# A change to a kernel

A Trainium2 kernel in Tile. Each change is traced through the code before it is run; then its result is given, and at the end why.

## The inputs

From the reference program:

~~~python
kernel_name = 'mk_recurrent_d1_jaxref_r4_34a3f0'
~~~

The reference program's inputs, by name, type and shape:

~~~text
L0_attn_x: float32 [4, 2048, 256]
L0_attn_Wq: float32 [256, 256]
L0_attn_bq: float32 [256]
L0_attn_Wk: float32 [256, 256]
L0_attn_bk: float32 [256]
L0_attn_Wv: float32 [256, 256]
L0_attn_bv: float32 [256]
L0_attn_gamma: float32 [1]
L0_ffn_w_gate: float32 [704, 256]
L0_ffn_w_up: float32 [704, 256]
L0_ffn_w_down: float32 [256, 704]
~~~

## The kernel

This version passes the check below.

~~~python
from contextlib import ExitStack
import concourse.bass as bass
import concourse.tile as tile
from concourse import mybir
from concourse.masks import make_identity
from concourse._compat import with_exitstack
F32 = mybir.dt.float32
BF16 = mybir.dt.bfloat16
F16 = mybir.dt.float16
AF = mybir.ActivationFunctionType
ALU = mybir.AluOpType
AX = mybir.AxisListType
LN_EPS = 1e-5
ATT_EPS = 1e-6
MIN_SCALE = 1e-12
BLK = 16
F16_EXPONENT = 0x7C00
DOWN = 1.0 - 3 * 2.0**-24
@with_exitstack
def kernel_body(
    ctx: ExitStack,
    tc: tile.TileContext,
    x: bass.AP,
    wq: bass.AP,
    bq: bass.AP,
    wk: bass.AP,
    bk: bass.AP,
    wv: bass.AP,
    bv: bass.AP,
    gamma: bass.AP,
    w_gate: bass.AP,
    w_up: bass.AP,
    w_down: bass.AP,
    out: bass.AP,
):
    nc = tc.nc
    B, C, L = x.shape
    FF = w_gate.shape[0]
    P = 128
    T = 2
    GT = T * P
    NG = C // GT
    N = B * NG
    KC = L // P
    NB = FF // 64
    HF = T * FF
    NIC = HF // P
    CB = P // BLK
    NS = NIC + T * L // P
    I32 = mybir.dt.int32
    U16 = mybir.dt.uint16
    ctx.enter_context(tc.manual_schedule())
    const = ctx.enter_context(tc.tile_pool(name="const", bufs=1))
    small = ctx.enter_context(tc.tile_pool(name="small", bufs=3))
    tok = ctx.enter_context(tc.tile_pool(name="tok", bufs=1))
    alg = ctx.enter_context(tc.tile_pool(name="alg", bufs=1))
    ps_tp = ctx.enter_context(tc.tile_pool(name="ps_tp", bufs=2, space=bass.MemoryType.PSUM))
    ps_gu = ctx.enter_context(tc.tile_pool(name="ps_gu", bufs=2, space=bass.MemoryType.PSUM))
    ps_od = ctx.enter_context(tc.tile_pool(name="ps_od", bufs=2, space=bass.MemoryType.PSUM))
    dram = ctx.enter_context(tc.tile_pool(name="dram", bufs=2, space=bass.MemoryType.DRAM))
    ps_at = ctx.enter_context(tc.tile_pool(name="ps_at", bufs=1, space=bass.MemoryType.PSUM))
    ps_gr = ctx.enter_context(tc.tile_pool(name="ps_gr", bufs=1, space=bass.MemoryType.PSUM))
    def group_of(t: bass.AP, n: int) -> bass.AP:
        b, g = divmod(n, NG)
        return t[b, g * GT : (g + 1) * GT, :].rearrange("(p t) d -> p t d", t=T)
    x_sb = {}
    def load_x(n: int):
        if n < N:
            xt = tok.tile([P, T, L], F32, tag="x", name=f"x_{n}", bufs=6)
            nc.sync.dma_start(xt, group_of(x, n))
            x_sb[n] = xt
    x_last = {}
    def reload_x(n: int):
        if 0 <= n < N:
            x_last[n] = tok.tile([P, T, L], F32, tag="xl", name=f"xl_{n}", bufs=3)
            nc.sync.dma_start(x_last[n], group_of(x, n))
    chunks = [(j0, min(4, NB - j0)) for j0 in range(0, NB, 4)]
    wgu_n = []
    load_x(0)
    for j0, nb in chunks:
        if j0 == 4:
            for n in range(1, 4):
                load_x(n)
        w = tok.tile([P, HF], F32, tag="h", name=f"wgu_n{j0}", bufs=4)
        rows = slice(j0 * 64, (j0 + nb) * 64)
        for p0, part, queue in ((0, w_gate, nc.scalar), (64, w_up, nc.sync)):
            queue.dma_start(
                w[p0 : p0 + 64, 0 : nb * L].rearrange("p (j k) -> p j k", k=L),
                part[rows, :].rearrange("(j p) k -> p j k", p=64),
            )
        wgu_n.append(w)
    wqk_n = const.tile([P, 2, KC, L], F32, tag="wqk_n", name="wqk_n")
    nc.sync.dma_start(wqk_n[:, 0], wq.rearrange("(t p) k -> p t k", p=P))
    nc.sync.dma_start(wqk_n[:, 1], wk.rearrange("(t p) k -> p t k", p=P))
    wv_sb = const.tile([P, KC, L + 2], F32, tag="wv", name="wv_sb")
    for i in range(2):
        o = i * (P + 1)
        nc.sync.dma_start(
            wv_sb[:, :, o : o + P], wv[:, i * P : (i + 1) * P].rearrange("(t p) k -> p t k", p=P)
        )
    bqk_col = const.tile([P, 2 * KC], F32, tag="bqk", name="bqk_col")
    nc.sync.dma_start(bqk_col[:, 0:KC], bq.rearrange("(c p) -> p c", p=P))
    nc.sync.dma_start(bqk_col[:, KC:], bk.rearrange("(c p) -> p c", p=P))
    nc.sync.dma_start(wv_sb[:, :, P], bv.rearrange("(c p) -> p c", p=P))
    gam = const.tile([P, 1], F32, tag="gam", name="gam")
    nc.sync.dma_start(gam, gamma.partition_broadcast(P))
    load_x(4)
    load_x(5)
    load_x(6)
    ident = const.tile([P, P], F32, tag="ident", name="ident")
    make_identity(nc, ident)
    nc.gpsimd.memset(wv_sb[:, :, L + 1 : L + 2], 1.0)
    xns = []
    for i in range(5):
        xn = const.tile([P, T, L + 1], F32, tag=f"xn{i}", name=f"xn{i}")
        nc.gpsimd.memset(xn[:, :, L : L + 1], 1.0)
        xns.append(xn)
    nc.scalar.activation(small.tile([P, 1], F32, tag="warm", name="warm"), ident[:, 0:1], AF.Silu)
    def largest(sc: bass.AP, src: bass.AP):
        nc.vector.tensor_reduce(
            sc, src.rearrange("p a (n k) -> p a n k", k=BLK), AX.X, ALU.max, apply_absolute_value=True
        )
    def inverse(sc: bass.AP, nm: str, turned=None) -> bass.AP:
        n = sc.shape[1]
        tag = "invw" if turned is None else "inv"
        inv = small.tile([P, NS * CB], F32, tag=tag, name=f"inv_{nm}", bufs=2)[:, 0:n]
        nc.vector.tensor_scalar(sc, sc, 1.0 / 6.0, MIN_SCALE, ALU.mult, ALU.max)
        if turned is None:
            nc.vector.reciprocal(inv, sc)
        else:
            nc.vector.reciprocal(inv.rearrange("p (g b) -> p g b", b=CB), turned)
        return inv
    def over(src: bass.AP, inv: bass.AP, F: int, kind: str, nm: str, sc=None):
        a = src.shape[1]
        most = T * L if kind == "x" else HF
        tag, bufs = {"x": ("yx", 2), "h": ("yh", 1), "w": ("hqt", 2)}[kind]
        y = tok.tile([P, most], F32, tag=tag, name=f"y_{nm}", bufs=bufs)[:, 0:F]
        nc.vector.scalar_tensor_tensor(
            y.rearrange("p (a n k) -> p a n k", a=a, k=BLK),
            src.rearrange("p a (n k) -> p a n k", k=BLK),
            DOWN,
            inv.rearrange("p (a n) -> p a n", a=a).unsqueeze(3).to_broadcast([P, a, F // a // BLK, BLK]),
            ALU.mult,
            ALU.mult,
        )
        return sc, y, F, kind, nm
    def scaled(src: bass.AP, F: int, kind: str, nm: str, multiplier=nc.vector):
        n, a = F // BLK, src.shape[1]
        most = T * L if kind == "x" else HF
        sc = small.tile([P, most // BLK], F32, tag="scx" if kind == "x" else "sch", name=f"sc_{nm}")[:, 0:n]
        largest(sc, src)
        inv = inverse(sc, nm)
        if multiplier is nc.vector:
            return over(src, inv, F, kind, nm, sc)
        nc.vector.tensor_scalar(inv, inv, DOWN, None, ALU.mult)
        y = tok.tile([P, most], F32, tag="hqt", name=f"y_{nm}", bufs=2)[:, 0:F]
        multiplier.tensor_tensor(
            y.rearrange("p (a n k) -> p a n k", a=a, k=BLK),
            src.rearrange("p a (n k) -> p a n k", k=BLK),
            inv.rearrange("p (a n) -> p a n", a=a).unsqueeze(3).to_broadcast([P, a, n // a, BLK]),
            ALU.mult,
        )
        return sc, y, F, kind, nm
    def short(state):
        sc, y, F, kind, nm = state
        most = T * L if kind == "x" else HF
        t = tok.tile([P, most], F16, tag="tx" if kind == "x" else "th", name=f"t_{nm}", bufs=2)[:, 0:F]
        upper = y.bitcast(BF16).rearrange("p (f two) -> p f two", two=2)[:, :, 1]
        nc.scalar.activation(t, upper, AF.Copy, scale=1.0 + 2.0**-9)
        return t
    def on_grid(state, t):
        sc, y, F, kind, nm = state
        most = T * L if kind == "x" else HF
        m = tok.tile([P, most], BF16, tag="mx" if kind == "x" else "mh", name=f"m_{nm}")[:, 0:F]
        nc.vector.tensor_scalar(m.bitcast(U16), t.bitcast(U16), F16_EXPONENT, None, ALU.bitwise_and)
        nc.vector.tensor_scalar(m, m.bitcast(F16), 1.0, 96.0, ALU.max, ALU.mult)
        q = t.bitcast(BF16)
        nc.vector.tensor_tensor(q, m, t, ALU.add)
        nc.vector.tensor_tensor(q, q, m, ALU.subtract)
        return q
    def rounded(state, t, multiplier=nc.vector) -> bass.AP:
        return rescaled(state, on_grid(state, t), multiplier)
    def rescaled(state, q, multiplier=nc.vector) -> bass.AP:
        sc, y, F, kind, nm = state
        multiplier.tensor_tensor(
            y.rearrange("p (n k) -> p n k", k=BLK),
            q.rearrange("p (n k) -> p n k", k=BLK),
            sc.unsqueeze(2).to_broadcast([P, F // BLK, BLK]),
            ALU.mult,
        )
        return y
    def inv_sqrt(dst: bass.AP, v: bass.AP, nm: str):
        first = inv_sqrt_first(v, nm)
        inv_sqrt_steps(dst, v, *first)
    def inv_sqrt_first(v: bass.AP, nm: str):
        shape = list(v.shape)
        y = small.tile(shape, F32, tag=f"isq_y{shape}", name=f"isq_y_{nm}")
        r = small.tile(shape, F32, tag=f"isq_r{shape}", name=f"isq_r_{nm}")
        nc.vector.tensor_scalar(y.bitcast(I32), v.bitcast(I32), 1, None, ALU.logical_shift_right)
        nc.vector.tensor_scalar(
            y.bitcast(I32), y.bitcast(I32), -1.0, float(0x5F3759DF), ALU.mult, ALU.add
        )
        return y, r
    def inv_sqrt_steps(dst: bass.AP, v: bass.AP, y: bass.AP, r: bass.AP):
        for i in range(3):
            nc.gpsimd.tensor_tensor(r, y, y, ALU.mult)
            nc.gpsimd.tensor_tensor(r, r, v, ALU.mult)
            nc.gpsimd.tensor_scalar(r, r, -0.5, 1.5, ALU.mult, ALU.add)
            nc.gpsimd.tensor_tensor(y if i < 2 else dst, y, r, ALU.mult)
    stats, xnt, xqt, hs, gates = {}, {}, {}, {}, {}
    grams, whole, ready = {}, {}, {}
    def statistics(*ns: int):
        ns = [n for n in ns if n < N]
        if not ns:
            return
        K = T * len(ns)
        mv = small.tile([P, 3 * T, 2], F32, tag="mv", name=f"mv_{ns[0]}")[:, 0:K, :]
        st = small.tile([P, 3 * T, 6], F32, tag="bn", name=f"bn_{ns[0]}", bufs=2)[:, 0:K, :]
        for i, n in enumerate(ns):
            for t in range(T):
                nc.vector.bn_stats(st[:, i * T + t, :], x_sb[n][:, t, :])
        for i in range(K):
            nc.vector.bn_aggr(mv[:, i, :], st[:, i, :])
        ve = small.tile([P, 3 * T], F32, tag="ve", name=f"ve_{ns[0]}", bufs=2)[:, 0:K]
        nc.vector.tensor_scalar(ve, mv[:, :, 1], LN_EPS, None, ALU.add)
        return ns, mv, ve, inv_sqrt_first(ve, f"ln{ns[0]}")
    def deviations(state):
        if state is None:
            return
        ns, mv, ve, first = state
        K = T * len(ns)
        rstd = small.tile([P, 3 * T], F32, tag="rstd", name=f"rstd_{ns[0]}")[:, 0:K]
        shift = small.tile([P, 3 * T], F32, tag="shift", name=f"shift_{ns[0]}")[:, 0:K]
        nc.gpsimd.tensor_scalar(shift, mv[:, :, 0], -1.0, None, ALU.mult)
        inv_sqrt_steps(rstd, ve, *first)
        nc.gpsimd.tensor_tensor(shift, shift, rstd, ALU.mult)
        for i, n in enumerate(ns):
            part = slice(i * T, (i + 1) * T)
            stats[n] = rstd[:, part], shift[:, part]
    def normalize(n: int):
        if n >= N:
            return
        rstd, shift = stats.pop(n)
        for t in range(T):
            nc.scalar.activation(
                xns[n % len(xns)][:, t, 0:L],
                x_sb[n][:, t, :],
                AF.Identity,
                scale=rstd[:, t : t + 1],
                bias=shift[:, t : t + 1],
            )
    def evict(dst: bass.AP, src: bass.AP):
        nc.scalar.copy(dst, src)
    def gram_step(n: int):
        if n >= N:
            return
        b, g = divmod(n, NG)
        if g == 0:
            grams[b] = ps_gr.tile([P, 512], F32, tag="gram", name=f"gram_{b}")
        xn = xns[n % len(xns)]
        for t in range(T):
            for c, o in ((0, 0), (1, L + 1)):
                nc.tensor.matmul(
                    grams[b][:, o : o + L + 1 - c * P],
                    xn[:, t, c * P : (c + 1) * P],
                    xn[:, t, c * P : L + 1],
                    start=(g == 0 and t == 0 and c == 0),
                    stop=(g == NG - 1 and t == T - 1),
                    skip_group_check=True,
                )
    def turn_xn(n: int):
        if n >= N:
            return
        xn = xns[n % len(xns)]
        tp = ps_tp.tile([P, 512], F32, tag="tp", name=f"tp_xn{n}")
        for c in range(KC):
            for t in range(T):
                o = c * GT + t * P
                nc.tensor.transpose(tp[:, o : o + P], xn[:, t, c * P : (c + 1) * P], ident)
        xt = tok.tile([P, KC, GT], F32, tag="xnt", name=f"xnt_{n}", bufs=11)
        evict(xt.rearrange("p c t -> p (c t)"), tp)
        xnt[n] = xt
    def tokens(n: int) -> bass.AP:
        return xns[n % len(xns)][:, :, 0:L]
    def scale_x(n: int):
        return scaled(tokens(n), T * L, "x", f"x{n}")
    def xqt_tile(n: int):
        xqt[n] = tok.tile([P, T, KC, P], F32, tag="xqt", name=f"xqt_{n}", bufs=2)
        return xqt[n].rearrange("p t c k -> p (t c k)")
    def turn_xq(n: int, xq: bass.AP):
        tp = ps_tp.tile([P, 512], F32, tag="tp", name=f"tp_xq{n}")
        for o in range(0, T * L, P):
            nc.tensor.transpose(tp[:, o : o + P], xq[:, o : o + P], ident)
        evict(xqt_tile(n), tp)
    scales, spread_sc, turned = {}, {}, {}
    def scale_h(n: int, m: int = N):
        ng = NS if m < N else NIC
        scales[n] = small.tile([P, NS * CB], F32, tag="scs", name=f"scs_{n}", bufs=2)[:, 0 : ng * CB]
        sc = scales[n].rearrange("p (b g) -> p g b", b=CB)
        src = hs.pop(n).rearrange("p (t f) -> p t f", t=T)
        largest(sc[:, 0:NIC, :], src)
        if m < N:
            largest(sc[:, NIC:, :], tokens(m))
        inv = inverse(scales[n], f"h{n}", sc)
        inv_x[n] = inv[:, NIC * CB :]
        return over(src, inv[:, 0 : NIC * CB], HF, "h", f"h{n}")
    inv_x = {}
    def scale_x_of(n: int, h: int):
        return over(tokens(n), inv_x.pop(h), T * L, "x", f"x{n}")
    def turn_scales(key):
        sc = scales.pop(key)
        n = sc.shape[1]
        tp = ps_tp.tile([P, 512], F32, tag="tp", name=f"tp_sc{key}")
        nc.tensor.transpose(tp[0:n, 0:P], sc, ident)
        st = small.tile([P, P], F32, tag="sct", name=f"sct_{key}", bufs=2)
        evict(st[0:n, :], tp[0:n, 0:P])
        there = dram.tile([NS * CB, P], F32, tag="there", name=f"there_{key}")
        nc.sync.dma_start(there[0:n, :], st[0:n, :])
        se = tok.tile([P, NS * P], F32, tag="se", name=f"se_{key}", bufs=2)[:, 0 : n * BLK]
        nc.sync.dma_start(
            se,
            there[0:n, :]
            .rearrange("(b g) t -> b (g t)", b=CB)
            .unsqueeze(1)
            .to_broadcast([CB, BLK, n * BLK]),
        )
        se = se.rearrange("p (g t) -> p g t", t=P)
        spread_sc[key] = se
    def turn_q(kind: str, n: int, q: bass.AP):
        F = q.shape[1]
        qt = tok.tile([P, F // P, P], BF16, tag=f"qt{kind}", name=f"qt_{kind}{n}", bufs=2 if kind == "h" else 1)
        nc.sync.dma_start_transpose(qt, q)
        turned[kind, n] = qt
    def rescale_x(n: int, key: int):
        nc.vector.tensor_tensor(
            xqt_tile(n),
            turned.pop(("x", n)).rearrange("p g t -> p (g t)"),
            spread_sc[key][:, NIC:, :].rearrange("p g t -> p (g t)"),
            ALU.mult,
        )
    def rescale_h(n: int):
        ht = tok.tile([P, HF], F32, tag="hqt", name=f"hqt_{n}", bufs=2)
        hqt[n] = ht.rearrange("p (g t) -> p g t", t=P)
        nc.vector.tensor_tensor(
            ht,
            turned.pop(("h", n)).rearrange("p g t -> p (g t)"),
            spread_sc[n][:, 0:NIC, :].rearrange("p g t -> p (g t)"),
            ALU.mult,
        )
    def gate_up(n: int, t: int, j0: int, nb: int):
        if n not in hs:
            hs[n] = tok.tile([P, HF], F32, tag="h", name=f"h_{n}", bufs=4)
        gu = ps_gu.tile([P, 512], F32, tag="gu", name=f"gu_{n}_{t}_{j0}")
        for c in range(KC):
            nc.tensor.matmul(
                gu[:, : nb * P],
                xqt[n][:, t, c, :],
                wgu[:, c, j0 * P : (j0 + nb) * P],
                start=(c == 0),
                stop=(c == KC - 1),
            )
        pair = gu[:, : nb * P].rearrange("p (j s f) -> p j s f", s=2, f=64)
        si = tok.tile([P, 4, 64], F32, tag="si", name=f"si_{n}_{t}_{j0}", bufs=3)
        nc.scalar.activation(si[:, :nb, :], pair[:, :, 0, :], AF.Silu)
        up = tok.tile([P, 4, 64], F32, tag="up", name=f"up_{n}_{t}_{j0}", bufs=3)
        nc.scalar.copy(up[:, :nb, :], pair[:, :, 1, :])
        o = t * FF + j0 * 64
        nc.gpsimd.tensor_tensor(
            hs[n][:, o : o + nb * 64],
            si[:, :nb, :].rearrange("p j f -> p (j f)"),
            up[:, :nb, :].rearrange("p j f -> p (j f)"),
            ALU.mult,
        )
    hqt = {}
    def down(n: int):
        od = ps_od.tile([P, T, L], F32, tag="od", name=f"dn_{n}")
        half = NIC // T
        for t in range(T):
            for i in range(half + 1):
                nc.tensor.matmul(
                    od[:, t, :],
                    hqt[n][:, t * half + i, :],
                    wdt[:, t * (half + 1) + i, :],
                    start=(i == 0),
                    stop=(i == half),
                )
        hqt.pop(n)
        return od
    def gate_of(n: int, od):
        gate = tok.tile([P, T, L], F32, tag="gate", name=f"gate_{n}", bufs=7)
        nc.scalar.activation(gate, od, AF.Silu)
        gates[n] = gate
    zero = alg.tile([P, 512], BF16, tag="zero", name="zero")
    nc.gpsimd.memset(zero, 0.0)
    def open_bank(pool, tag: str):
        od = pool.tile([P, 512], F32, tag=tag, name=f"zero_{tag}")
        nc.tensor.matmul(od, zero[:, 0:P], zero, start=True, stop=True)
    def preset(n: int, pool=ps_at, tag: str = "at"):
        m_b = whole[n // NG][1]
        ready[n] = pool.tile([P, T, L], F32, tag=tag, name=f"at_{n}")
        nc.scalar.copy(ready[n], m_b.unsqueeze(1).to_broadcast([P, T, L]))
    def attend(n: int):
        M = whole[n // NG][0]
        xt = xnt.pop(n)
        for t in range(T):
            for c in range(KC):
                nc.tensor.matmul(
                    ready[n][:, t, :],
                    xt[:, c, t * P : (t + 1) * P],
                    M[:, c, :],
                    start=False,
                    stop=(c == KC - 1),
                    skip_group_check=True,
                )
    def gated(n: int, od):
        nc.vector.tensor_tensor(gates[n], gates[n], od, ALU.mult)
    def finish(n: int, adder):
        if n < 0:
            return
        gate = gates.pop(n)
        adder.tensor_tensor(gate, gate, x_last.pop(n), ALU.add)
        to_store.append((n, gate))
    to_store = []
    def store():
        while to_store:
            n, gate = to_store.pop()
            nc.sync.dma_start(group_of(out, n), gate)
    def spread_rows(dst: bass.AP, t: bass.AP, nm: str):
        ps = ps_tp.tile([P, 512], F32, tag="tp", name=f"pb_{nm}")
        for c in range(KC):
            nc.tensor.transpose(
                ps[:, c * P : (c + 1) * P], t[:, c : c + 1].to_broadcast([P, P]), ident
            )
        evict(dst, ps[:, 0:L])
    def attention(b: int):
        gram = grams[b]
        S = alg.tile([P, KC, L + 1], F32, tag="S", name=f"S_{b}")
        evict(S[:, 0, :], gram[:, 0 : L + 1])
        evict(S[:, 1, P : L + 1], gram[:, L + 1 : L + 2 + P])
        yield
        yield
        yield
        ps = ps_tp.tile([P, 512], F32, tag="tp", name=f"pS_{b}")
        nc.tensor.transpose(ps[:, 0:P], S[:, 0, P:L], ident)
        evict(S[:, 1, 0:P], ps[:, 0:P])
        u_b = alg.tile([P, L], F32, tag="row", name=f"ub_{b}", bufs=2)
        spread_rows(u_b, S[:, :, L], f"u{b}")
        n2 = small.tile([P, 2 * KC], F32, tag="n2", name=f"n2_{b}", bufs=1)
        ru = small.tile([P, 2 * KC], F32, tag="ru", name=f"ru_{b}", bufs=1)
        Q = alg.tile([P, KC, L], F32, tag="Q", name=f"Q_{b}")
        yield
        yield
        xs = []
        for i, (pool, tag) in enumerate(
            ((ps_od, "od"), (ps_tp, "tp"), (ps_tp, "tp"), (ps_od, "od"))
        ):
            ps = pool.tile([P, 512], F32, tag=tag, name=f"px_{b}_{i}")
            for k in range(KC):
                nc.tensor.matmul(
                    ps[:, 0 : L + 1],
                    wqkt[:, k, i * P : (i + 1) * P],
                    S[:, k, :],
                    start=(k == 0),
                    stop=(k == KC - 1),
                )
            xs.append(ps)
        yield
        yield
        yield
        for i, ps in enumerate(xs):
            s, t = divmod(i, KC)
            prod = alg.tile([P, L], F32, tag="prod", name=f"prod_{b}_{i}")
            nc.vector.scalar_tensor_tensor(
                prod,
                ps[:, 0:L],
                1.0,
                wqk_n[:, s, t, :],
                ALU.mult,
                ALU.mult,
                accum_out=n2[:, i : i + 1],
            )
            nc.vector.tensor_copy(ru[:, i : i + 1], ps[:, L : L + 1])
            if s == 0:
                nc.vector.scalar_tensor_tensor(
                    Q[:, t, :], u_b, bqk_col[:, i : i + 1], ps[:, 0:L], ALU.mult, ALU.add
                )
        yield
        r = small.tile([P, 2 * KC], F32, tag="r", name=f"r_{b}", bufs=1)
        nc.vector.tensor_tensor(r, ru, nb_col, ALU.add)
        nc.vector.tensor_tensor(ru, ru, r, ALU.add)
        nc.vector.tensor_tensor(ru, ru, bqk_col, ALU.mult)
        nc.vector.tensor_tensor(n2, n2, ru, ALU.add)
        inv = small.tile([P, 2 * KC], F32, tag="invn", name=f"inv_{b}", bufs=1)
        inv_sqrt(inv, n2, f"n{b}")
        nc.gpsimd.tensor_tensor(r, r, inv, ALU.mult)
        yield
        yield
        yield
        yield
        for t in range(KC):
            nc.vector.tensor_scalar(Q[:, t, :], Q[:, t, :], inv[:, t : t + 1], None, ALU.mult)
        yield
        ps = ps_tp.tile([P, KC, L], F32, tag="tp", name=f"pq_{b}")
        for k in range(KC):
            for t in range(KC):
                nc.tensor.transpose(
                    ps[:, k, t * P : (t + 1) * P], Q[:, t, k * P : (k + 1) * P], ident
                )
        R = alg.tile([P, KC, L], F32, tag="S", name=f"R_{b}")
        evict(R, ps)
        yield
        yield
        r_b = alg.tile([P, L], F32, tag="row", name=f"rb_{b}", bufs=2)
        spread_rows(r_b, r[:, 0:KC], f"r{b}")
        ps = ps_od.tile([P, KC, L], F32, tag="od", name=f"pa_{b}")
        for c in range(KC):
            j = slice(L + c * P, L + (c + 1) * P)
            for k in range(KC):
                nc.tensor.matmul(
                    ps[:, c, :], wqkt[:, k, j], R[:, k, :], start=(k == 0), stop=(k == KC - 1)
                )
        yield
        yield
        yield
        G1 = alg.tile([P, KC, L], F32, tag="G1", name=f"G1_{b}")
        for c in range(KC):
            i = KC + c
            nc.vector.scalar_tensor_tensor(
                G1[:, c, :], r_b, bqk_col[:, i : i + 1], ps[:, c, :], ALU.mult, ALU.add
            )
            nc.vector.tensor_scalar(
                G1[:, c, :], G1[:, c, :], inv[:, i : i + 1], 1.0, ALU.mult, ALU.add
            )
        pts = []
        for t in range(KC):
            ps = ps_tp.tile([P, 512], F32, tag="tp", name=f"pm_{b}_{t}")
            for k in range(KC):
                nc.tensor.matmul(
                    ps[:, 0 : L + 2],
                    G1[:, k, t * P : (t + 1) * P],
                    wv_sb[:, k, :],
                    start=(k == 0),
                    stop=(k == KC - 1),
                )
            pts.append(ps)
        yield
        yield
        yield
        tg = small.tile([P, KC], F32, tag="tg", name=f"tg_{b}", bufs=1)
        for t, ps in enumerate(pts):
            nc.vector.scalar_tensor_tensor(
                tg[:, t : t + 1], r[:, t : t + 1], ATT_EPS, ps[:, L + 1 : L + 2], ALU.mult, ALU.add
            )
        nc.vector.reciprocal(tg, tg)
        nc.vector.tensor_scalar(tg, tg, gam, None, ALU.mult)
        MT = alg.tile([P, KC, L + 1], F32, tag="Q", name=f"MT_{b}")
        for t, ps in enumerate(pts):
            d = slice(t * (P + 1), t * (P + 1) + P)
            rest = slice(0, P + 1) if t else slice(P, L + 1)
            nc.vector.scalar_tensor_tensor(
                MT[:, t, d], ps[:, d], tg[:, t : t + 1], ident, ALU.mult, ALU.add
            )
            nc.vector.tensor_scalar(MT[:, t, rest], ps[:, rest], tg[:, t : t + 1], None, ALU.mult)
        yield
        ps = ps_tp.tile([P, KC, L], F32, tag="tp", name=f"pM_{b}")
        for k in range(KC):
            o = k * (P + 1)
            for t in range(KC):
                nc.tensor.transpose(ps[:, k, t * P : (t + 1) * P], MT[:, t, o : o + P], ident)
        M = alg.tile([P, KC, L], F32, tag="M", name=f"M_{b}", bufs=2)
        evict(M, ps)
        m_b = alg.tile([P, L], F32, tag="mrow", name=f"mb_{b}", bufs=2)
        spread_rows(m_b, MT[:, :, P], f"m{b}")
        whole[b] = M, m_b
    wgu = const.tile([P, KC, NB * P], F32, tag="wgu", name="wgu")
    def scale_gu(i: int, multiplier):
        nb = chunks[i][1]
        return scaled(wgu_n[i][:, 0 : nb * L].unsqueeze(1), nb * L, "w", f"gu{i}", multiplier)
    def turn_gu(i: int, wz):
        j0, nb = chunks[i]
        for c in range(KC):
            tp = ps_tp.tile([P, 512], F32, tag="tp", name=f"tp_gu{j0}_{c}")
            for j in range(nb):
                nc.tensor.transpose(
                    tp[:, j * P : (j + 1) * P], wz[:, j * L + c * P : j * L + (c + 1) * P], ident
                )
            evict(wgu[:, c, j0 * P : (j0 + nb) * P], tp[:, : nb * P])
    wdt = const.tile([P, NIC + 1, L], F32, tag="wdt", name="wdt")
    def turn_d(wdz):
        half = NIC // T
        H = P // 2
        ends = small.tile([P, KC, P], F32, tag="ends", name="ends", bufs=1)
        w3 = wdz.rearrange("p (t f) -> p t f", t=KC)
        nc.scalar.copy(ends[:, :, 0:H], w3[:, :, FF - H : FF])
        nc.scalar.copy(ends[:, :, H:P], w3[:, :, 0:H])
        nc.gpsimd.memset(wdt[H:P, half, :], 0.0)
        nc.gpsimd.memset(wdt[0:H, half + 1, :], 0.0)
        for i in range(0, NIC - 1, 2):
            tp = ps_tp.tile([P, 512], F32, tag="tp", name=f"tp_d{i}")
            at = [i + k if i + k < half else i + k + 2 for k in range(2)]
            for k in range(2):
                f0 = at[k] * P if at[k] < half else (at[k] - half - 2) * P + H
                for t in range(KC):
                    nc.tensor.transpose(
                        tp[:, k * L + t * P : k * L + (t + 1) * P], w3[:, t, f0 : f0 + P], ident
                    )
            for k in range(2):
                evict(wdt[:, at[k], :], tp[:, k * L : (k + 1) * L])
        tp = ps_tp.tile([P, 512], F32, tag="tp", name="tp_d")
        for t in range(KC):
            nc.tensor.transpose(tp[:, t * P : (t + 1) * P], ends[:, t, :], ident)
        evict(wdt[0:H, half, :], tp[0:H, 0:L])
        evict(wdt[H:P, half + 1, :], tp[H:P, 0:L])
    wqkt = const.tile([P, KC, 2 * L], F32, tag="wqkt", name="wqkt")
    def turn_qk():
        for c in range(KC):
            tp = ps_tp.tile([P, 512], F32, tag="tp", name=f"tp_qk{c}")
            for s in range(2):
                for t in range(KC):
                    o = s * L + t * P
                    nc.tensor.transpose(
                        tp[:, o : o + P], wqk_n[:, s, t, c * P : (c + 1) * P], ident
                    )
            evict(wqkt[:, c, :], tp)
    nb_col = const.tile([P, 2 * KC], F32, tag="nb", name="nb_col")
    def spread_biases():
        nc.gpsimd.tensor_scalar(nb_col, bqk_col, float(C), None, ALU.mult)
    def pieces(n: int, i: int):
        for t in range(T):
            gate_up(n, t, *chunks[i])
    open_bank(ps_at, "at")
    deviations(statistics(0))
    w0 = scale_gu(0, nc.vector)
    normalize(0)
    tw = short(w0)
    deviations(statistics(1, 2, 3))
    s_x = scale_x(0)
    tx = short(s_x)
    gram_step(0)
    turn_xn(0)
    wz = rounded(w0, tw)
    normalize(1)
    xz = rounded(s_x, tx)
    turn_gu(0, wz)
    turn_xq(0, xz)
    w1 = scale_gu(1, nc.gpsimd)
    pieces(0, 0)
    gram_step(1)
    normalize(2)
    s_x = scale_x(1)
    tx = short(s_x)
    tw = short(w1)
    w2 = scale_gu(2, nc.gpsimd)
    turn_xn(1)
    gram_step(2)
    turn_xn(2)
    normalize(3)
    wz = rounded(w1, tw)
    tw = short(w2)
    turn_gu(1, wz)
    turn_xq(1, rounded(s_x, tx))
    moments = statistics(4, 5, 6)
    pieces(0, 1)
    deviations(moments)
    gram_step(3)
    turn_xn(3)
    wz = rounded(w2, tw)
    pieces(1, 0)
    turn_gu(2, wz)
    s_x = scale_x(2)
    normalize(4)
    tx = short(s_x)
    pieces(1, 1)
    wd_n = tok.tile([P, NS * P], F32, tag="se", name="wd_n", bufs=2)[:, 0:HF]
    nc.sync.dma_start(
        wd_n.rearrange("p (t i) -> p t i", t=KC), w_down.rearrange("(t p) i -> p t i", p=P)
    )
    load_x(7)
    load_x(8)
    xz = rounded(s_x, tx)
    s_x = scale_x(3)
    tx = short(s_x)
    pieces(0, 2)
    turn_xq(2, xz)
    pieces(1, 2)
    xz = rounded(s_x, tx)
    s_x = scale_x(4)
    tx = short(s_x)
    pieces(2, 0)
    turn_xq(3, xz)
    turn_qk()
    wd = scaled(wd_n.unsqueeze(1), HF, "w", "d")
    pieces(2, 1)
    turn_xq(4, rounded(s_x, tx))
    h_state = scale_h(0)
    pieces(2, 2)
    th = short(h_state)
    spread_biases()
    att = None
    def turn():
        if att:
            next(att, None)
    def close(f: int, adder):
        if f in ready:
            gated(f, ready.pop(f))
            finish(f, adder)
    for s in range(2, N - 1):
        load_x(s + 7)
        reload_x(s - 7)
        more_x = s + 3 < N
        now = [s - 1] if s < N - 3 else [s - 1, s] if s == N - 3 else [s]
        before = [s - 2] if s < N - 2 else [s - 2, s - 1]
        work = []
        def take(h: int):
            work.append((h, scale_h(h, s + 3)))
        if s == 2:
            gram_step(4)
            turn_scales(0)
            turn_q("h", 0, on_grid(h_state, th))
            normalize(5)
            pieces(3, 0)
            pieces(3, 1)
            turn_xn(4)
            pieces(3, 2)
            gram_step(5)
            take(1)
            ths = [short(h_state) for h, h_state in work]
        else:
            pieces(s + 1, 0)
            gram_step(s + 3)
            pieces(s + 1, 1)
            if more_x and (s + 3) % NG == NG - 1:
                att = attention((s + 3) // NG)
            turn()
            take(now[0])
            if s == 3:
                pieces(s + 1, 2)
                turn_d(wdz)
            if s < N - 2:
                ths = [short(h_state) for h, h_state in work]
            if s > 3:
                pieces(s + 1, 2)
        if s % 2:
            deviations(moments)
        turn()
        close(s - 8, nc.gpsimd)
        for h in now[1:]:
            take(h)
            ths.append(short(work[-1][1]))
        if more_x:
            s_x = scale_x_of(s + 3, now[0])
            tx = short(s_x)
        if 4 < s + 2 < N:
            rescale_x(s + 2, s - 2)
        if s == N - 3:
            rescale_h(before.pop())
        turn_xn(s + 3)
        turn()
        if s >= 7:
            preset(s - 7)
        if s >= 3:
            od = down(s - 3)
        for h in now:
            turn_scales(h)
        turn()
        if s >= 3:
            gate_of(s - 3, od)
        if s >= 7:
            attend(s - 7)
        turn()
        if s == N - 2:
            ths = [short(h_state) for h, h_state in work]
            turn()
            rescale_h(before[0])
        for (h, h_state), th in zip(work, ths):
            turn_q("h", h, on_grid(h_state, th))
        if s < N - 2:
            turn()
        if more_x:
            turn_q("x", s + 3, on_grid(s_x, tx))
        if s == 2:
            wdz = rounded(wd, short(wd))
        if s < N - 2:
            for h in before:
                rescale_h(h)
        store()
        normalize(s + 4)
        if s % 2 == 0:
            moments = statistics(s + 5, s + 6)
        turn()
    n = N - 1
    f = n - 7
    turn()
    turn()
    od = down(n - 3)
    while next(att, att) is not att:
        pass
    gate_of(n - 3, od)
    rescale_h(n - 2)
    close(f - 1, nc.gpsimd)
    h_state = scale_h(n)
    store()
    banks = (ps_at, "at"), (ps_gr, "gram"), (ps_gu, "gu"), (ps_gu, "gu")
    for bank in banks[1:]:
        open_bank(*bank)
    reload_x(f)
    reload_x(f + 1)
    for i in range(f + 2, N):
        x_last[i] = x_sb[i]
    for i in range(3):
        preset(f + i, *banks[i])
    th = short(h_state)
    preset(f + 3, *banks[3])
    od = down(n - 2)
    turn_scales(n)
    gate_of(n - 2, od)
    turn_q("h", n, on_grid(h_state, th))
    rescale_h(n - 1)
    for i in range(4):
        attend(f + i)
        close(f + i, nc.gpsimd)
        store()
        preset(f + i + 4, *banks[i])
    od = down(n - 1)
    rescale_h(n)
    gate_of(n - 1, od)
    for i in (4, 5):
        attend(f + i)
        close(f + i, nc.gpsimd)
    store()
    od = down(n)
    gate_of(n, od)
    attend(n - 1)
    close(n - 1, nc.gpsimd)
    store()
    attend(n)
    at, gate, x_n = ready.pop(n), gates.pop(n), x_last.pop(n)
    for t in range(T):
        nc.vector.tensor_tensor(gate[:, t, :], gate[:, t, :], at[:, t, :], ALU.mult)
        nc.vector.tensor_tensor(gate[:, t, :], gate[:, t, :], x_n[:, t, :], ALU.add)
        nc.sync.dma_start(group_of(out, n)[:, t, :], gate[:, t, :])
_INS = [
    'L0_attn_x',
    'L0_attn_Wq',
    'L0_attn_bq',
    'L0_attn_Wk',
    'L0_attn_bk',
    'L0_attn_Wv',
    'L0_attn_bv',
    'L0_attn_gamma',
    'L0_ffn_w_gate',
    'L0_ffn_w_up',
    'L0_ffn_w_down',
]
_OUTS = [((4, 2048, 256), 'float32')]
def kernel(**inputs):
    import numpy as _np
    import concourse.bacc as _bacc
    import concourse.tile as _tile
    from concourse import mybir as _mybir
    from concourse.bass_utils import run_bass_kernel_spmd as _run
    nc = _bacc.Bacc("TRN2", target_bir_lowering=False, num_devices=1)
    arrays, args = {}, []
    for name in _INS:
        a = _np.ascontiguousarray(inputs[name])
        arrays[f"in_{name}_dram"] = a
        args.append(nc.dram_tensor(f"in_{name}_dram", a.shape, _mybir.dt.from_np(a.dtype), kind="ExternalInput").ap())
    for i, (shape, dtype) in enumerate(_OUTS):
        dt = _mybir.dt.from_np(_np.dtype(dtype))
        args.append(nc.dram_tensor(f"out_{i}_dram", shape, dt, kind="ExternalOutput").ap())
    with _tile.TileContext(nc) as tc:
        kernel_body(tc, *args)
    r = _run(nc, [arrays], core_ids=[0])
    got = tuple(r.results[0][f"out_{i}_dram"] for i in range(len(_OUTS)))
    return got[0]
~~~

## The check

Each version is built for the chip and then run in the instruction-level simulator with its race detector on. The run must end, and the outputs must be finite and agree with the reference within bounds. A version can fail by a data race, a semaphore race, a deadlock, NaN or inf, wrong values, a read of memory that it has not written, or a refusal by the build. The simulator fills memory that was never written with NaN and refuses most reads of bytes that still belong to an earlier tile. Tile gives a tile its slot at its first write; tiles of one tag take their slots in the order in which the code first writes them, while other ready work may be reordered; a deadlock over slots is found when the kernel is built.

## Change 1, to the kernel above

~~~diff
--- before.py
+++ after.py
@@ -78,17 +78,15 @@
     wgu_n = []
     load_x(0)
     for j0, nb in chunks:
-        if j0 == 4:
-            for n in range(1, 4):
-                load_x(n)
         w = tok.tile([P, HF], F32, tag="h", name=f"wgu_n{j0}", bufs=4)
         rows = slice(j0 * 64, (j0 + nb) * 64)
-        for p0, part, queue in ((0, w_gate, nc.scalar), (64, w_up, nc.sync)):
+        for p0, part, queue in ((0, w_gate, nc.sync if j0 else nc.scalar), (64, w_up, nc.sync)):
             queue.dma_start(
                 w[p0 : p0 + 64, 0 : nb * L].rearrange("p (j k) -> p j k", k=L),
                 part[rows, :].rearrange("(j p) k -> p j k", p=64),
             )
         wgu_n.append(w)
+        load_x(len(wgu_n))
     wqk_n = const.tile([P, 2, KC, L], F32, tag="wqk_n", name="wqk_n")
     nc.sync.dma_start(wqk_n[:, 0], wq.rearrange("(t p) k -> p t k", p=P))
     nc.sync.dma_start(wqk_n[:, 1], wk.rearrange("(t p) k -> p t k", p=P))
@@ -285,7 +283,8 @@
     def scale_x(n: int):
         return scaled(tokens(n), T * L, "x", f"x{n}")
     def xqt_tile(n: int):
-        xqt[n] = tok.tile([P, T, KC, P], F32, tag="xqt", name=f"xqt_{n}", bufs=2)
+        tag, bufs = ("gate", 7) if n < 4 else ("xqt", 2)
+        xqt[n] = tok.tile([P, T, KC, P], F32, tag=tag, name=f"xqt_{n}", bufs=bufs)
         return xqt[n].rearrange("p t c k -> p (t c k)")
     def turn_xq(n: int, xq: bass.AP):
         tp = ps_tp.tile([P, 512], F32, tag="tp", name=f"tp_xq{n}")
@@ -633,7 +632,7 @@
     w0 = scale_gu(0, nc.vector)
     normalize(0)
     tw = short(w0)
-    deviations(statistics(1, 2, 3))
+    deviations(statistics(1))
     s_x = scale_x(0)
     tx = short(s_x)
     gram_step(0)
@@ -643,54 +642,56 @@
     xz = rounded(s_x, tx)
     turn_gu(0, wz)
     turn_xq(0, xz)
-    w1 = scale_gu(1, nc.gpsimd)
-    pieces(0, 0)
-    gram_step(1)
-    normalize(2)
     s_x = scale_x(1)
     tx = short(s_x)
+    moments = statistics(2, 3)
+    gram_step(1)
+    turn_xn(1)
+    w1 = scale_gu(1, nc.gpsimd)
+    xz = rounded(s_x, tx)
+    deviations(moments)
     tw = short(w1)
+    pieces(0, 0)
+    turn_xq(1, xz)
+    normalize(2)
     w2 = scale_gu(2, nc.gpsimd)
-    turn_xn(1)
+    wz = rounded(w1, tw)
+    tw = short(w2)
+    pieces(1, 0)
+    s_x = scale_x(2)
+    tx = short(s_x)
+    normalize(3)
+    turn_gu(1, wz)
     gram_step(2)
     turn_xn(2)
-    normalize(3)
-    wz = rounded(w1, tw)
-    tw = short(w2)
-    turn_gu(1, wz)
-    turn_xq(1, rounded(s_x, tx))
-    moments = statistics(4, 5, 6)
+    wz = rounded(w2, tw)
     pieces(0, 1)
-    deviations(moments)
+    turn_xq(2, rounded(s_x, tx))
     gram_step(3)
     turn_xn(3)
-    wz = rounded(w2, tw)
-    pieces(1, 0)
+    pieces(1, 1)
     turn_gu(2, wz)
-    s_x = scale_x(2)
-    normalize(4)
+    load_x(7)
+    s_x = scale_x(3)
     tx = short(s_x)
-    pieces(1, 1)
+    pieces(2, 0)
+    moments = statistics(4, 5, 6)
+    pieces(2, 1)
     wd_n = tok.tile([P, NS * P], F32, tag="se", name="wd_n", bufs=2)[:, 0:HF]
     nc.sync.dma_start(
         wd_n.rearrange("p (t i) -> p t i", t=KC), w_down.rearrange("(t p) i -> p t i", p=P)
     )
-    load_x(7)
     load_x(8)
     xz = rounded(s_x, tx)
-    s_x = scale_x(3)
-    tx = short(s_x)
+    deviations(moments)
+    normalize(4)
     pieces(0, 2)
-    turn_xq(2, xz)
+    turn_xq(3, xz)
     pieces(1, 2)
-    xz = rounded(s_x, tx)
     s_x = scale_x(4)
     tx = short(s_x)
-    pieces(2, 0)
-    turn_xq(3, xz)
     turn_qk()
     wd = scaled(wd_n.unsqueeze(1), HF, "w", "d")
-    pieces(2, 1)
     turn_xq(4, rounded(s_x, tx))
     h_state = scale_h(0)
     pieces(2, 2)
~~~

### Trace

1. The diff, hunk by hunk.
 - Weight loads: `w_gate` goes to `nc.sync if j0 else nc.scalar`. The block `if j0 == 4` is removed and `load_x(len(wgu_n))` added. Tags "h" (4 slots), "x" (6).
 - `xqt_tile`: tag "gate" (7) for n < 4, otherwise "xqt" (2).
 - `statistics(1, 2, 3)` becomes `statistics(1)`, with `statistics(2, 3)` later. Tags mv, bn, ve, isq_y/isq_r, rstd, shift.
 - Prologue reordered: `scale_x`, `short`, `rounded`, `turn_*`, `gram_step`, `pieces`, `normalize`, `load_x(7)`, `load_x(8)`, `wd_n`. Tags yx, tx, mx, scx, hqt, th, invw, tp, gu, h, se; the gram bank.

2. Sizes. C=2048 and L=256, so NG=8 and N=32. The code uses chunks 0, 1, 2 only. `turn_d` walks `range(0, NIC - 1, 2)` plus one split chunk with `half = NIC // T`, so NIC=NB is odd: 9 or 11. Either gives j0 = 0, 4, 8: three chunks.

3. Are x_1 to x_3 each loaded exactly once? After each `wgu_n.append(w)`, `len(wgu_n)` is 1, 2, 3, so `load_x(1)`, `load_x(2)`, `load_x(3)` follow. Then 4, 5, 6 stand unchanged, and the write order is 0..6 as before. x_6 is the seventh tile of six slots and waits for x_0's readers, `statistics(0)` and `normalize(0)`. Those need only x_0, issued first. Does the blocked sync queue hold back something they need? Everything ahead of `load_x(6)` on sync is a load into a fresh slot, and the next sync DMA is `load_x(7)`. No cycle.

4. Queue change for `w_gate`. The two DMAs of a chunk write partitions 0-63 and 64-127 of one tile and need no mutual order. The readers, `largest` and the multiply in `scaled`, depend on both; Tile generates the waits from the accesses, whichever queue issues. No dtype cast is involved, so sync is a legal issuer. Closed.

5. The later x loads. `load_x(7)` takes x_1's slot; its last reader `normalize(1)` is above. `load_x(8)` takes x_2's; `normalize(2)` is above. At s=2 `load_x(9)` takes x_3's; `normalize(3)` is above. At s=3 `load_x(10)` takes x_4's, read by `statistics(4, 5, 6)` and `normalize(4)`, both in the prologue. `normalize(5)` and `normalize(6)` remain at s=2, before x_11 and x_12 at s=4 and 5.

6. The "gate" tag with xqt tiles. Bytes: [T, KC, P] fp32 = 2·2·128·4 = 2048; [T, L] fp32 = 2·256·4 = 2048. The slot does not grow. First writes in order: xqt_0..xqt_3 in slots 0-3, gate_0 at s=3 in slot 4, gate_1 in 5, gate_2 in 6, gate_3 at s=6 in slot 0. Does any xqt have a reader after its successor's write? xqt_0, 1, 2 are last read by `pieces(0, 2)`, `pieces(1, 2)`, `pieces(2, 2)` before the loop; xqt_3 by `pieces(3, 2)` at s=2, and gate_6 is written at s=9. None.
 From then on gate_n follows gate_{n-7}. At s=10 gate_7 needs gate_0, which `close(s - 8, ...)` finished at s=8 and `store()` sent that iteration. A middle trip, s=15: gate_12 replaces gate_5, closed at s=13. In the tail, `gate_of(n - 3)` = gate_28 follows gate_21, closed at s=29; gate_29 follows gate_22, closed at s=30 and stored. gate_30 follows gate_23, closed by `close(f - 1)` with f=24 and stored. gate_31 follows gate_24, closed and stored as i=0 of the loop of four. Held.

7. The "xqt" tag now begins with xqt_4 and then xqt_5 (`rescale_x(s + 2, ...)` from s=3). xqt_6 at s=4 takes xqt_4's slot, whose readers `pieces(4, ...)` ran at s=3. `gate_up` reads by `xqt[n]`, so the name resolves whatever the tag.

8. Statistics. `statistics(1)` has K=2, `(2, 3)` K=4, `(4, 5, 6)` K=6, all within 3*T=6. The isq tags carry the shape: [128, 2], [128, 4], [128, 6]. All existed: K=2 from `statistics(0)`, K=6 from the triples, K=4 from the loop pairs. So there is no new space.
 Is `moments` overwritten before use? `statistics(2, 3)` is consumed by `deviations(moments)` before `normalize(2)`; the next value, from `(4, 5, 6)`, is consumed before `normalize(4)`. The next assignment, `statistics(7, 8)`, is at the end of s=2 and consumed at s=3. Each `stats.pop(n)` for 0..6 has an entry.
 rstd has 3 slots: rstd_0, rstd_1, rstd_2, then rstd_4 over rstd_0 (`normalize(0)` done). rstd_7 at s=3 goes over rstd_1, rstd_9 at s=5 over rstd_2, rstd_11 at s=7 over rstd_4, whose last reader `normalize(6)` is at s=2. shift and mv likewise. ve_2 over ve_0 waits for the GpSimd steps of `deviations(0)`, issued above.

9. Python variables. `s_x, tx` for x1 become `xz` before `turn_xq(1, xz)`; x2 goes straight into `turn_xq(2, rounded(s_x, tx))` before `s_x = scale_x(3)`; x3 goes into `xz` before `turn_xq(3, xz)`, ahead of `scale_x(4)`. `tw = short(w1)` is consumed by `wz = rounded(w1, tw)` before `tw = short(w2)`. That `wz` reaches `turn_gu(1, wz)` before `wz = rounded(w2, tw)`, which reaches `turn_gu(2, wz)`. No mix-up.

10. Are all producers ahead of the matmuls? `pieces(0, 0)`: `turn_gu(0)`, `turn_xq(0)`. `pieces(1, 0)`: `turn_xq(1)`. `pieces(0, 1)`, `pieces(1, 1)`: `turn_gu(1)`. `pieces(2, 0)`, `pieces(2, 1)`: `turn_xq(2)` and `turn_gu(1)`. `pieces(0, 2)`, `(1, 2)`, `(2, 2)`: `turn_gu(2)`. All nine pieces of groups 0-2 are present, and `scale_h(0)` comes after `pieces(0, 2)`. `scale_x(4)` comes after `normalize(4)`.

11. Slot cycles in the rotated temporaries: does an older tile have an access after the newer tile's first write?
 - hqt (2): gu2 over gu0, after `turn_gu(0)`; d over gu1, after `turn_gu(1)`; hqt_0 over gu2, after `turn_gu(2)`; hqt_1 at s=3 over d, after `turn_d`.
 - yx (2): x2 after `turn_xq(0)`, x3 after `turn_xq(1)`, x4 after `turn_xq(2)`.
 - th (2): gu2 over gu0, whose `rounded(w0, tw)` is above; d over gu1.
 - invw (2): gu0, x0, x1, gu1, gu2, x2, x3, ...; each one's only late reader is its own multiply, issued inside `scaled`. The GpSimd multiply of gu1 only delays x2's reciprocal.
 - h (4): three weights, h_0 fourth; h_1 over chunk 0, after `scale_gu(0)`; h_2 over chunk 1, after `scale_gu(1)`; h_3 at s=2 over chunk 2.
 - se: `wd_n` is still first. mx and mh: one slot, used whole inside each `on_grid`.
 All point backwards in program order, so in-order queues cannot close a cycle.

12. The gram bank. Steps 0, 1, 2, 3 keep their order, then 4 at s=2. Only g=0, t=0, c=0 has `start`. By the Trainium skill's PSUM page that clears the whole bank's bits on the written quadrants, and the second column range, 257 on, then overwrites on bits found clear and accumulates afterwards. Both ranges are disjoint, and no other `start` enters that bank until the batch is evicted. `xnt` writes keep the order 0, 1, 2, 3, 4. `normalize(5)` into `xns[0]` comes long after group 0's readers.

13. Arithmetic: each group's statistics, scale and rounding use the same operations as before; only batching changes. GpSimd still gets only SBUF operands.

14. Weighing. No fault was found. The riskiest new access is the sharing of the "gate" slots: gate_6 at s=9 takes xqt_3's bytes, last read by `pieces(3, 2)` in the s == 2 branch, and the steady rotation stays at seven. The forecast is a pass; what remains is an overlooked slot cycle.

Verdict before the run: it passes the check (chance of passing: 92 in 100).

### Result

The version passed the check.

## Why change 1 passed

A near version deadlocked:

~~~text
DeadlockException: Deadlock detected!
Tile xqt_2_462 (needed by I-463, InstTensorCopy from kernel.py::251) is waiting for a slot of tag 'xqt' of pool 'tok' (bufs=2); all of that tag's slots are held by xqt_0_266, xqt_1_358.
Tile tp_gu8_0_491 (needed by I-492, InstMatmult from kernel.py::582) is waiting for a slot of tag 'tp' of pool 'ps_tp' (bufs=2); all of that tag's slots are held by tp_xn3_468, tp_xq2_457.
If the tiles on a line above must be live at the same time, raise bufs= for their tag or give some of them another tag.
  line 871, in kernel: with _tile.TileContext(nc) as tc:
~~~

From that version to this one:

~~~diff
--- before.py
+++ after.py
@@ -284,5 +284,6 @@
         return scaled(tokens(n), T * L, "x", f"x{n}")
     def xqt_tile(n: int):
-        xqt[n] = tok.tile([P, T, KC, P], F32, tag="xqt", name=f"xqt_{n}", bufs=2)
+        tag, bufs = ("gate", 7) if n < 4 else ("xqt", 2)
+        xqt[n] = tok.tile([P, T, KC, P], F32, tag=tag, name=f"xqt_{n}", bufs=bufs)
         return xqt[n].rearrange("p t c k -> p (t c k)")
     def turn_xq(n: int, xq: bass.AP):
~~~

The weak place is the new prologue order. `turn_xq(2, rounded(s_x, tx))` now comes before `pieces(0, 2)`, the last reader of xqt_0. The old code had `pieces(0, 2)` ahead of `turn_xq(2, xz)`, and it passed with two xqt slots.

The near version keeps `tag="xqt"` with `bufs=2` for every group. Its message says xqt_2 waits while xqt_0 and xqt_1 hold both slots. xqt_0 is released only after `pieces(0, 2)`, which reads the third chunk of `wgu` written by `turn_gu(2, wz)`. That call needs a "tp" slot for tp_gu8_0, and tp_xn3 and tp_xq2 hold both. tp_xq2 can only be emptied by the copy into xqt_2, so the cycle closes. That tp_xn3's copy sits behind that copy on ScalarE is likely; the message does not name it.

The line `tag, bufs = ("gate", 7) if n < 4 else ("xqt", 2)` breaks it. xqt_0 to xqt_3 each get an unused slot of seven, since gate_0 is first written at s=3. xqt_2's copy therefore waits for no earlier tile, and tp_xq2 drains. The xqt tiles' last reads precede gate_3 to gate_6. The rule, from the message and the section on the check, is that a first write needs a free slot. The simulator pass settles nothing about a chip run, which was not run.

The trace in hindsight. The forecast was right. Step 6 decided it: four distinct "gate" slots for xqt_0 to xqt_3, with the last readers listed. It never noted that `turn_xq(2, ...)` now precedes `pieces(0, 2)`, so step 14 names gate_6's reuse as the riskiest access instead of xqt_2's first write.

Step 11 is false at "d over gu1" for the th tag: `th = short(h_state)` for h0 comes first. The order is gu0, gu1, gu2, h0, h1, d, so h0 takes gu1's slot and d takes h0's, after h0's `on_grid` and `turn_q`. Step 11 also leaves out "tp", the second tag in the near version's cycle. The pass settles the doubt about an overlooked slot cycle in the build.

To carry over. When a reordered prologue moves a tile's first write ahead of an older tile's last reader, count that tag's slots at the new place, and check whether the reader needs a PSUM slot that the blocked copy would free.
